# A change to a kernel

A Trainium2 kernel in raw Bass. Each change is traced through the code before it is run; then its result is given, and at the end why.

## The inputs

From the reference program:

~~~python
kernel_name = 'mk_conv_preact_d1_conv_nchw64_3bdc3f'
_drawn_inputs = setup_inputs
def setup_inputs(seed: int = 0):
    np.random.seed(seed)
    _w = jnp.asarray
    def _rec_inputs():
        import jax
        import jax.numpy as jnp
        _gk = jax.random.key(seed)
        x = -7.791e-05 + 0.5477 * jax.random.normal(jax.random.fold_in(_gk, 1), (16, 64, 256, 256), jnp.float32)
        return x
    x = _rec_inputs()
    def _L0_conv_setup():
        import jax, jax.numpy as jnp
        import numpy as np
        EPS = 0.001
        key = jax.random.key(seed)
        k1, k2 = jax.random.split(key)
        B, C, W, H = (16, 64, 256, 256)
        x = jax.random.normal(k1, (B, C, W, H), dtype=jnp.float32)
        keep = (jax.random.uniform(k2, (B, W, H)) < 0.3).astype(jnp.float32)
        x = x * keep[:, None, :, :]
        return {'x': x}
    _L0_conv_all = _L0_conv_setup()
    _L0_conv_in = {k: v for k, v in _L0_conv_all.items() if k in ()}
    del _L0_conv_all
    return {
        "x": x,
    }
def setup_inputs(seed=0):
    import zlib
    import numpy as np
    out = dict(_drawn_inputs(seed))
    spreads = {}
    factors = {}
    for name, (base, spread) in spreads.items():
        noise = np.random.default_rng([zlib.crc32(name.encode()), seed]).standard_normal(out[name].shape)
        drawn = base * np.exp(spread * noise) if base else spread * noise
        out[name] = jnp.asarray(drawn.astype(out[name].dtype))
    for name, factor in factors.items():
        out[name] = (out[name] * factor).astype(out[name].dtype)
    return out
~~~

## The kernel

This version passes the check below. Lines that stand in the diff are not repeated here, as marked.

~~~python
from contextlib import ExitStack
import concourse.bass as bass
from concourse import mybir
ALU = mybir.AluOpType
ACT = mybir.ActivationFunctionType
F32 = mybir.dt.float32
U8 = mybir.dt.uint8
I32 = mybir.dt.int32
AX_X = mybir.AxisListType.X
P = 128
GROUPS = 32
# ... lines 12 to 52 stand in the diff
            return ctx.enter_context(nc.sbuf_tensor(name, shape, dt))
        def psum(name, shape):
# ... lines 55 to 112 stand in the diff
        counted = sem("counted")
        flag_ready = sem("flag_ready")
        mask_given = sem("mask_given")
        mask_spread = sem("mask_spread")
        tile_loaded = sem("tile_loaded")
        tile_step = sem("tile_step")
# ... lines 119 to 140 stand in the diff
            for j in range(TILES):
# ... lines 142 to 181 stand in the diff
            pool.wait_ge(consts_ready, 5)
            pool.affine_select(out=unit_matrix, in_=unit_matrix, compare_op=ALU.is_equal, fill=0.0, base=0,
                               pattern=[[-1, P]], channel_multiplier=1).then_inc(consts_ready, 1)
# ... lines 185 to 233 stand in the diff
        def _(pe):
            def small(n, out_, lhsT, rhs, start=True, stop=True):
                pe.wait_ge(small_in, n)
                nc.tensor.matmul(out_, lhsT, rhs, start=start, stop=stop).then_inc(small_out, 1)
# ... lines 238 to 254 stand in the diff
                        m = u * ADDS + flushed.index(i)
# ... lines 256 to 276 stand in the diff
            V = nc.vector
            steps = [0]
            def note(ins):
                steps[0] += 1
                ins.then_inc(dve_step, 1)
                return steps[0]
# ... lines 283 to 371 stand in the diff
                if done >= 2:
# ... lines 373 to 406 stand in the diff
                link(V.reciprocal(inv_total, inv_total))
                dve.wait_ge(mask_spread, 16 * MASK_MOVES)
                def then(k, ins):
                    ins.then_inc(tile_step, 1)
                    dve.wait_ge(tile_step, k)
# ... lines 412 to 441 stand in the diff
                        tile_g(1, u, a, k + 1)
                        then(k + 2, V.tensor_scalar(tile_b, tile_a, bn_mean[:, bass.ds(u, 1)], None, ALU.subtract))
                        then(k + 3, V.tensor_tensor(tile_a, tile_b, mask[:, a, :], ALU.mult))
# ... lines 445 to 468 stand in the diff
                        tile_g(2, u, a, k + 1)
                        then(k + 2, V.tensor_scalar(tile_b, mask[:, a, :], -1.0, 1.0, ALU.mult, ALU.add))
                        dve.wait_ge(tile_stored, u * (HALVES * 16) + (a + 1) * 16)
                        then(k + 3, V.scalar_tensor_tensor(out=tile_y, in0=mask[:, a, :], scalar=all_inv[:, bass.ds(u, 1)],
                                                           in1=tile_b, op0=ALU.mult, op1=ALU.add))
                        then(k + 4, V.tensor_tensor(tile_b, tile_a, tile_y, ALU.mult))
                        then(k + 5, V.tensor_tensor(tile_y, tile_b, tile_x, ALU.add))
                        dve.sem_inc(tile_used, 1)
                        dve.sem_inc(tile_out, 1)
            dve.wait_ge(flag_ready, 1)
            any_left_out = dve.value_load(left_out[0:1, 0:1], min_val=0, max_val=B * W * H)
            with dve.If(any_left_out > 0):
                general()
            dve.nop()
def kernel(x):
    import numpy as _np
    import concourse.bacc as _bacc
    from concourse.bass_utils import run_bass_kernel_spmd as _run
    nc = _bacc.Bacc("TRN2", target_bir_lowering=False, num_devices=1)
    a = _np.ascontiguousarray(x)
    x_dram = nc.dram_tensor("in_x_dram", a.shape, mybir.dt.from_np(a.dtype), kind="ExternalInput").ap()
    out_dram = nc.dram_tensor("out_0_dram", a.shape, F32, kind="ExternalOutput").ap()
    norm_conv_kernel(nc, x_dram, out_dram)
    r = _run(nc, [{"in_x_dram": a}], core_ids=[0])
    return r.results[0]["out_0_dram"]
~~~

## The check

Each version is built for the chip and then run in the instruction-level simulator with its race detector on. The run must end, and the outputs must be finite and agree with the reference within bounds. A version can fail by a data race, a semaphore race, a deadlock, NaN or inf, wrong values, a read of memory that it has not written, or a refusal by the build. The simulator fills memory that was never written with NaN and refuses most reads of bytes that still belong to an earlier tile.

## Change 1, to the kernel above

~~~diff
--- before.py
+++ after.py
@@ -12,41 +12,37 @@
 GN_EPS = 1e-5
 BN_EPS = 1e-3
 BLK = 512
-SUB_BLOCKS = 2
-OUT_SUBS = 2
 HALVES = 2
-RING = 5
+TILE_IMAGES = 4
+RING = 10
 G_BUFS = 3
 FLUSH_BANKS = 3
 KEPT_BANKS = 4
-STORE_PARTS = 2
-STATS = 6
+TRIPLE = 3
 def norm_conv_kernel(nc: bass.Bass, x: bass.AP, out: bass.AP):
     B, C, W, H = x.shape
     UNITS = GROUPS
     UNIT_C = C // GROUPS
-    IMAGES = B // HALVES
-    Q = P // IMAGES
-    PARTS = Q // UNIT_C
-    N = W * H // PARTS
+    ROWS = P // UNIT_C
+    N = W * H // ROWS
     BLOCKS = N // BLK
-    SUB = SUB_BLOCKS * BLK
-    TILES = UNITS * HALVES
-    TILE_SUBS = N // SUB
-    UNIT_SUBS = HALVES * TILE_SUBS
-    OUT = OUT_SUBS * SUB
-    TILE_OUTS = N // OUT
-    PART = N // STORE_PARTS
-    PART_OUTS = PART // OUT
-    ROWS = P // UNIT_C
-    assert UNIT_C == 2 and SUB_BLOCKS == 2 and Q == 16 and ROWS * SUB_BLOCKS == P
-    EVERY = UNIT_SUBS // KEPT_BANKS
-    kept = [i for i in range(UNIT_SUBS) if i % EVERY == EVERY - 1]
-    flushed = [i for i in range(UNIT_SUBS) if i not in kept]
+    UNIT_TILES = B // TILE_IMAGES
+    TILES = UNITS * UNIT_TILES
+    TILE_N = TILE_IMAGES * N
+    TILE_BLOCKS = TILE_IMAGES * BLOCKS
+    UNIT_BLOCKS = B * BLOCKS
+    BLOCK_STATS = 2 * TRIPLE
+    FOLDS = 2 * BLOCKS
+    FOLD_N = BLK // 2
+    assert UNIT_C == 2 and BLOCKS == 2 and ROWS * BLOCKS == P and RING * TILE_N == 10 * 4096
+    EVERY = B // KEPT_BANKS
+    kept = [i for i in range(B) if i % EVERY == EVERY - 1]
+    flushed = [i for i in range(B) if i not in kept]
     ADDS = len(flushed)
     SMALLS = 4
-    x_rows, out_rows = (t.rearrange("b c w h -> b (c w h)").rearrange("(a i) (u q n) -> a u q i n", a=HALVES, u=UNITS, q=Q)
-                        for t in (x, out))
+    pool_images = [i for i in range(B) if i % 3 == 2]
+    act_images = [i for i in range(B) if i not in pool_images]
+    x_rows, out_rows = (t.rearrange("b c w h -> b (c w h)").rearrange("b (u p n) -> u p b n", u=UNITS, p=P) for t in (x, out))
     ctx = ExitStack()
     with ctx:
         def sb(name, shape, dt=F32):
@@ -55,58 +51,62 @@
             return ctx.enter_context(nc.psum_tensor(name, shape, F32))
         def sem(name):
             return ctx.enter_context(nc.semaphore(name))
-        slots = sb("slots", [P, RING * N])
-        g = sb("g", [P, G_BUFS, SUB])
+        slots = sb("slots", [P, RING * TILE_N])
+        g = sb("g", [P, G_BUFS, N])
         sums = sb("sums", [P, ADDS, BLK])
-        stats = sb("stats", [P, HALVES, BLOCKS * STATS])
-        mv = sb("mv", [P, HALVES, 2])
-        group_mean = sb("group_mean", [P, TILES])
-        group_rstd = sb("group_rstd", [P, TILES])
-        out_scale = sb("out_scale", [P, TILES])
-        out_bias = sb("out_bias", [P, TILES])
-        pairs = sb("pairs", [P, 9, HALVES])
-        dev, second, std, half, guess, newton, minus_mean, z, var_g = (pairs[:, i, :] for i in range(9))
-        shifted = sb("shifted", [P, HALVES])[:, :]
-        square = sb("square", [P, HALVES])[:, :]
-        col = sb("col", [P, 8])
-        z_sum, bn_std, bn_half, bn_guess, bn_newton, bn_inv, n_max, inv_total = (col[:, i:i + 1] for i in range(8))
+        stats = sb("stats", [P, 2, UNIT_BLOCKS * BLOCK_STATS])
+        group_mean = sb("group_mean", [P, UNITS * B])
+        group_rstd = sb("group_rstd", [P, UNITS * B])
+        group_bias = sb("group_bias", [P, 2, B])
+        out_scale = sb("out_scale", [P, 2, B])
+        out_bias = sb("out_bias", [P, 2, B])
+        dev = sb("dev", [P, B, FOLDS])
+        spread = sb("spread", [P, B, FOLDS])
+        by_image = sb("by_image", [P, 6, B])
+        var, std, half, guess, newton, rstd_square = (by_image[:, i, :] for i in range(6))
+        col = sb("col", [P, 11])
+        (z_sum, shifted_sum, var_sum, bn_std, bn_half, bn_guess, bn_newton, bn_inv, n_max, inv_total, bn_mean_col) = (
+            col[:, i:i + 1] for i in range(11))
         eps = sb("eps", [P, 2])
         group_avg = sb("group_avg", [P, P])
         chan_avg = sb("chan_avg", [P, P])
-        ones = sb("ones", [P, P])
         pair_sum = sb("pair_sum", [P, ROWS])
-        image_of_row = sb("image_of_row", [P, IMAGES])
-        unit_matrix = slots[:, (RING - 1) * N:(RING - 1) * N + P]
+        unit_matrix = slots[:, (RING - 1) * TILE_N:(RING - 1) * TILE_N + P]
         not_zero = sb("not_zero", [P, 2, BLK], U8)
-        n_part = sb("n_part", [P, UNIT_SUBS])
+        n_part = sb("n_part", [P, B])
         n_row = sb("n_row", [P, 1])[:, :]
         left_out = sb("left_out", [1, 1], I32)
-        tile_x, tile_a, tile_b, held, tile_y = (slots[:, i * N:(i + 1) * N] for i in range(5))
-        mask = held[:, 0:N // 2].bitcast(U8).rearrange("p (a n) -> p a n", a=HALVES)
-        mask_rows = held[:, N // 2:3 * N // 4].bitcast(U8).rearrange("p (k n) -> p k n", k=UNIT_SUBS)
-        tables = held[:, 3 * N // 4:3 * N // 4 + 6 * TILES].rearrange("p (i t) -> p i t", i=6)
-        tile_sums, first_g, first_work, with_pad, first_square, table_work = (tables[:, i, :] for i in range(6))
-        by_unit = held[:, 7 * N // 8:7 * N // 8 + 8 * UNITS].rearrange("p (i t) -> p i t", i=8)
-        total, bn_mean, bn_var, all_std, all_half, all_guess, all_newton, all_inv = (by_unit[:, i, :] for i in range(8))
-        few = held[:, 15 * N // 16:15 * N // 16 + 64]
-        n_rows, pad, has_pad, first_row = few[:, 0:2], few[:, 2:4], few[:, 4:6], few[:, 6:7]
-        n_diag = few[:, 16:16 + B].rearrange("p (a i) -> p a i", a=HALVES)
+        HALF = B // HALVES * N
+        tile_x, tile_a, tile_b, held, tile_y = (slots[:, i * HALF:(i + 1) * HALF] for i in range(5))
+        mask = held[:, 0:HALF // 2].bitcast(U8).rearrange("p (a n) -> p a n", a=HALVES)
+        mask_rows = held[:, HALF // 2:3 * HALF // 4].bitcast(U8).rearrange("p (k n) -> p k n", k=B)
+        first_g = held[:, 6144:6144 + UNITS * B]
+        first_work = held[:, 6656:6656 + UNITS * B]
+        tile_sums = held[:, 7168:7168 + UNITS * HALVES]
+        by_unit = held[:, 7232:7232 + 10 * UNITS].rearrange("p (i t) -> p i t", i=10)
+        (total, from_pad, bn_mean, bn_var, all_std, all_half, all_guess, all_newton, all_inv, both) = (
+            by_unit[:, i, :] for i in range(10))
+        few = held[:, 7680:7680 + 3 * B + 1]
+        pad, has_pad, n_image, first_row = few[:, 0:B], few[:, B:2 * B], few[:, 2 * B:3 * B], few[:, 3 * B:3 * B + 1]
         flush = [psum(f"flush{i}", [P, BLK]) for i in range(FLUSH_BANKS)]
         stay = [psum(f"stay{i}", [P, BLK]) for i in range(KEPT_BANKS)]
         small_ps = psum("small_ps", [P, BLK])
-        mean_ps, var_ps, bn_mean_ps, bn_var_ps = (small_ps[:, 0:2], small_ps[:, 2:4], small_ps[:, 4:5], small_ps[:, 5:6])
+        mean_ps, var_ps = (small_ps[:, i * B * FOLDS:(i + 1) * B * FOLDS] for i in range(2))
+        bn_mean_ps, bn_var_ps, count_ps = (small_ps[:, 128 + i:129 + i] for i in range(3))
         consts_ready = sem("consts_ready")
         matrices_ready = sem("matrices_ready")
         loaded = [sem(f"loaded{i}") for i in range(RING)]
-        stored = [[sem(f"stored{i}_{k}") for k in range(STORE_PARTS)] for i in range(RING)]
+        stored = [sem(f"stored{i}") for i in range(RING)]
         summed = sem("summed")
         dve_step = sem("dve_step")
         small_in = sem("small_in")
         small_out = sem("small_out")
+        sqrt_in = sem("sqrt_in")
         sqrt_out = sem("sqrt_out")
         rstd_ready = sem("rstd_ready")
         scale_ready = sem("scale_ready")
-        g_ready = sem("g_ready")
+        g_by_act = sem("g_by_act")
+        g_by_pool = sem("g_by_pool")
         g_summed = sem("g_summed")
         added = sem("added")
         out_ready = sem("out_ready")
@@ -119,22 +119,34 @@
         tile_used = sem("tile_used")
         tile_out = sem("tile_out")
         tile_stored = sem("tile_stored")
-        CONSTS, MATRICES = 8, 3 + Q
+        CONSTS, MATRICES = 8, 1
+        HALF_IMAGES = B // HALVES
         SUM_STEPS, SQUARE_STEPS, OUT_STEPS = 3, 4, 5
-        MASK_MOVES = UNIT_C * SUB_BLOCKS
-        def in_ring(j, first=0, n=N):
-            at = j % RING * N
-            return slots[:, at + first:at + first + n]
-        def in_dram(rows, j, first=0, n=N):
-            return rows[j % HALVES, j // HALVES, :, :, first:first + n]
-        def as_rows(v):
-            return v
+        MASK_MOVES = UNIT_C * BLOCKS
+        GENERAL_TILES = UNITS * HALVES
+        def in_ring(j):
+            at = j % RING * TILE_N
+            return slots[:, at:at + TILE_N].rearrange("p (i n) -> p i n", i=TILE_IMAGES)
+        def in_dram(rows, j):
+            i = j % UNIT_TILES * TILE_IMAGES
+            return rows[j // UNIT_TILES, :, i:i + TILE_IMAGES, :]
+        def image_in_ring(u, i):
+            return in_ring(u * UNIT_TILES + i // TILE_IMAGES)[:, i % TILE_IMAGES, :]
+        def triples(u):
+            return stats[:, u % 2, :].rearrange("p (i f t) -> p i f t", i=B, t=TRIPLE)
         def wait_for_load(engine, j):
             engine.wait_ge(loaded[j % RING], 16 * (j // RING + 1))
+        def wait_for_g(engine, u, i):
+            if i in pool_images:
+                engine.wait_ge(g_by_pool, u * len(pool_images) + pool_images.index(i) + 1)
+            else:
+                engine.wait_ge(g_by_act, u * len(act_images) + act_images.index(i) + 1)
+        def wait_for_g_buffer(engine, n):
+            if n >= G_BUFS:
+                engine.wait_ge(g_summed, (n + 1 - G_BUFS) * BLOCKS)
         def wait_for_all_stores(engine):
             for j in range(TILES - RING, TILES):
-                for k in range(STORE_PARTS):
-                    engine.wait_ge(stored[j % RING][k], 16 * (j // RING + 1))
+                engine.wait_ge(stored[j % RING], 16 * (j // RING + 1))
         block = ctx.enter_context(nc.Block())
         @block.sync
         def _(sp):
@@ -142,40 +154,39 @@
                 if j == RING - 1:
                     sp.wait_ge(matrices_ready, MATRICES)
                 if j >= RING:
-                    for k in range(STORE_PARTS):
-                        sp.wait_ge(stored[j % RING][k], 16 * (j // RING))
-                sp.dma_start(as_rows(in_ring(j)), in_dram(x_rows, j)).then_inc(loaded[j % RING], 16)
+                    sp.wait_ge(stored[j % RING], 16 * (j // RING))
+                sp.dma_start(in_ring(j), in_dram(x_rows, j)).then_inc(loaded[j % RING], 16)
             sp.wait_ge(flag_ready, 1)
             any_left_out = sp.value_load(left_out[0:1, 0:1], min_val=0, max_val=B * W * H)
             wait_for_all_stores(sp)
             with sp.If(any_left_out > 0):
                 sp.wait_ge(mask_given, 1)
                 for c in range(UNIT_C):
-                    for k in range(SUB_BLOCKS):
-                        into = mask[c * ROWS:(c + 1) * ROWS, :, :].rearrange("p a (m k n) -> p (a m) k n", k=SUB_BLOCKS, n=BLK)
-                        sp.dma_start(into[:, :, k, :],
-                                     mask_rows[k * ROWS:(k + 1) * ROWS, :, :]).then_inc(mask_spread, 16)
+                    for k in range(BLOCKS):
+                        into = mask[c * ROWS:(c + 1) * ROWS, :, :].rearrange("p a (i k n) -> p (a i) k n", k=BLOCKS, n=BLK)
+                        sp.dma_start(into[:, :, k, :], mask_rows[k * ROWS:(k + 1) * ROWS, :, :]).then_inc(mask_spread, 16)
+                def half_in_dram(rows, u, a):
+                    return rows[bass.ds(u, 1), :, a * HALF_IMAGES:(a + 1) * HALF_IMAGES, :].rearrange("o p i n -> (o p) i n")
+                def on_chip(v):
+                    return v.rearrange("p (i n) -> p i n", i=HALF_IMAGES)
                 for sweep in range(2):
                     with sp.Fori(0, UNITS) as u:
                         for a in range(HALVES):
-                            sp.wait_ge(tile_used, u * HALVES + (sweep * TILES + a + 1))
-                            sp.dma_start(as_rows(tile_x), x_rows[a, bass.ds(u, 1), :, :, :].rearrange(
-                                "o q i n -> (o q) i n")).then_inc(tile_loaded, 16)
+                            sp.wait_ge(tile_used, u * HALVES + (sweep * GENERAL_TILES + a + 1))
+                            sp.dma_start(on_chip(tile_x), half_in_dram(x_rows, u, a)).then_inc(tile_loaded, 16)
                 sp.sem_inc(tile_stored, 16)
                 with sp.Fori(0, UNITS) as u:
                     for a in range(HALVES):
-                        sp.wait_ge(tile_used, u * HALVES + (2 * TILES + a + 1))
-                        sp.dma_start(as_rows(tile_x), x_rows[a, bass.ds(u, 1), :, :, :].rearrange(
-                            "o q i n -> (o q) i n")).then_inc(tile_loaded, 16)
+                        sp.wait_ge(tile_used, u * HALVES + (2 * GENERAL_TILES + a + 1))
+                        sp.dma_start(on_chip(tile_x), half_in_dram(x_rows, u, a)).then_inc(tile_loaded, 16)
                         sp.wait_ge(tile_out, u * HALVES + (a + 1))
-                        sp.dma_start(out_rows[a, bass.ds(u, 1), :, :, :].rearrange("o q i n -> (o q) i n"),
-                                     as_rows(tile_y)).then_inc(tile_stored, 16)
-                sp.wait_ge(tile_stored, (TILES + 1) * 16)
+                        sp.dma_start(half_in_dram(out_rows, u, a), on_chip(tile_y)).then_inc(tile_stored, 16)
+                sp.wait_ge(tile_stored, (GENERAL_TILES + 1) * 16)
             sp.nop()
         @block.gpsimd
         def _(pool):
             pool.memset(unit_matrix, 1.0).then_inc(consts_ready, 1)
-            pool.memset(ones[:, :], 1.0).then_inc(consts_ready, 1)
+            pool.memset(group_avg[:, :], 1.0 / (P * FOLDS)).then_inc(consts_ready, 1)
             pool.memset(chan_avg[:, :], 0.0).then_inc(consts_ready, 1)
             pool.memset(eps[:, 0:1], GN_EPS).then_inc(consts_ready, 1)
             pool.memset(eps[:, 1:2], BN_EPS).then_inc(consts_ready, 1)
@@ -185,49 +196,56 @@
             for c in range(UNIT_C):
                 rows = slice(c * ROWS, (c + 1) * ROWS)
                 pool.wait_ge(consts_ready, 6 + c)
-                pool.memset(chan_avg[rows, rows], 1.0 / (HALVES * ROWS)).then_inc(consts_ready, 1)
+                pool.memset(chan_avg[rows, rows], 1.0 / (ROWS * B * FOLDS)).then_inc(consts_ready, 1)
             pool.wait_ge(consts_ready, CONSTS)
             for u in range(UNITS):
                 pool.wait_ge(rstd_ready, u + 1)
-                for i in range(UNIT_SUBS):
-                    n = u * UNIT_SUBS + i
-                    j = u * HALVES + i // TILE_SUBS
-                    if n >= G_BUFS:
-                        pool.wait_ge(g_summed, (n + 1 - G_BUFS) * SUB_BLOCKS)
-                    pool.tensor_scalar(g[:, n % G_BUFS, :], in_ring(j, i % TILE_SUBS * SUB, SUB),
-                                       group_mean[:, j:j + 1], group_rstd[:, j:j + 1],
-                                       ALU.subtract, ALU.mult).then_inc(g_ready, 1)
+                for i in pool_images:
+                    n = u * B + i
+                    wait_for_g_buffer(pool, n)
+                    pool.tensor_scalar(g[:, n % G_BUFS, :], image_in_ring(u, i), group_mean[:, n:n + 1],
+                                       group_rstd[:, n:n + 1], ALU.subtract, ALU.mult).then_inc(g_by_pool, 1)
             pool.nop()
         @block.scalar
         def _(act):
             act.wait_ge(consts_ready, CONSTS)
             nc.scalar.activation(bn_std, eps[:, 0:1], ACT.Sqrt).then_inc(sqrt_out, 1)
-            def square_roots(u):
-                act.wait_ge(small_out, u * SMALLS + 2)
-                nc.scalar.activation(std, var_ps, ACT.Sqrt, bias=eps[:, 0:1]).then_inc(sqrt_out, 1)
+            def normalise(u, i):
+                n = u * B + i
+                wait_for_g_buffer(act, n)
+                nc.scalar.activation(g[:, n % G_BUFS, :], image_in_ring(u, i), ACT.Identity,
+                                     bias=group_bias[:, u % 2, i:i + 1], scale=group_rstd[:, n:n + 1]).then_inc(g_by_act, 1)
+            def put_out(u, i):
+                wait_for_g(act, u, i)
+                v = image_in_ring(u, i)
+                nc.scalar.activation(v, v, ACT.Identity, bias=out_bias[:, u % 2, i:i + 1],
+                                     scale=out_scale[:, u % 2, i:i + 1]).then_inc(out_ready, 1)
+            def store(u, t):
+                j = u * UNIT_TILES + t
+                act.wait_ge(out_ready, (j + 1) * TILE_IMAGES)
+                act.dma_start(in_dram(out_rows, j), in_ring(j)).then_inc(stored[j % RING], 16)
+            for u in range(UNITS):
+                act.wait_ge(sqrt_in, u + 1)
+                nc.scalar.activation(std, var, ACT.Sqrt, bias=eps[:, 0:1]).then_inc(sqrt_out, 1)
+                act.wait_ge(rstd_ready, u + 1)
+                normalise(u, 0)
+                normalise(u, 1)
                 act.wait_ge(small_out, u * SMALLS + 4)
                 nc.scalar.activation(bn_std, bn_var_ps, ACT.Sqrt, bias=eps[:, 1:2]).then_inc(sqrt_out, 1)
-            def put_out(u):
                 act.wait_ge(scale_ready, (u + 1) * 2)
-                for a in range(HALVES):
-                    j = u * HALVES + a
-                    for k in range(TILE_OUTS):
-                        act.wait_ge(g_ready, j * TILE_SUBS + (k + 1) * OUT_SUBS)
-                        piece = in_ring(j, k * OUT, OUT)
-                        nc.scalar.activation(piece, piece, ACT.Identity, bias=out_bias[:, j:j + 1],
-                                             scale=out_scale[:, j:j + 1]).then_inc(out_ready, 1)
-                        if (k + 1) % PART_OUTS == 0:
-                            part = k // PART_OUTS
-                            act.wait_ge(out_ready, j * TILE_OUTS + k + 1)
-                            act.dma_start(in_dram(out_rows, j, part * PART, PART),
-                                          as_rows(in_ring(j, part * PART, PART))).then_inc(stored[j % RING][part], 16)
-            for u in range(UNITS):
-                square_roots(u)
-                put_out(u)
+                put_out(u, 0)
+                for i in range(2, B):
+                    if i in act_images:
+                        normalise(u, i)
+                    if (i - 1) % TILE_IMAGES == 0 and i > TILE_IMAGES:
+                        store(u, (i - 1) // TILE_IMAGES - 1)
+                    put_out(u, i - 1)
+                put_out(u, B - 1)
+                store(u, UNIT_TILES - 1)
             act.wait_ge(flag_ready, 1)
             any_left_out = act.value_load(left_out[0:1, 0:1], min_val=0, max_val=B * W * H)
             with act.If(any_left_out > 0):
-                act.wait_ge(small_in, UNITS * SMALLS + 6)
+                act.wait_ge(sqrt_in, UNITS + 1)
                 nc.scalar.activation(all_std, bn_var, ACT.Sqrt).then_inc(sqrt_out, 1)
             act.nop()
         @block.tensor
@@ -238,17 +256,16 @@
             pe.wait_ge(consts_ready, CONSTS)
             pe.wait_ge(matrices_ready, MATRICES)
             def statistics(u):
-                small(u * SMALLS + 1, mean_ps, group_avg[:, :], mv[:, :, 0])
-                small(u * SMALLS + 2, var_ps, group_avg[:, :], second)
+                small(u * SMALLS + 1, mean_ps, group_avg[:, :], triples(u)[:, :, :, 1])
+                small(u * SMALLS + 2, var_ps, group_avg[:, :], spread[:, :, :])
                 small(u * SMALLS + 3, bn_mean_ps, chan_avg[:, :], z_sum)
                 pe.wait_ge(small_in, u * SMALLS + 4)
-                for a in range(HALVES):
-                    last = nc.tensor.matmul(bn_var_ps, chan_avg[:, :], square[:, a:a + 1], start=a == 0, stop=a == 1)
-                last.then_inc(small_out, 1)
+                nc.tensor.matmul(bn_var_ps, chan_avg[:, :], var_sum, start=True, stop=False)
+                nc.tensor.matmul(bn_var_ps, chan_avg[:, :], shifted_sum, start=False, stop=True).then_inc(small_out, 1)
             def channel_sums(u):
-                for i in range(UNIT_SUBS):
-                    n = u * UNIT_SUBS + i
-                    pe.wait_ge(g_ready, n + 1)
+                for i in range(B):
+                    n = u * B + i
+                    wait_for_g(pe, u, i)
                     if i in kept:
                         bank, first, final = stay[kept.index(i)], u == 0, u == UNITS - 1
                     else:
@@ -256,21 +273,20 @@
                         bank, first, final = flush[m % FLUSH_BANKS], True, True
                         if m >= FLUSH_BANKS:
                             pe.wait_ge(added, m + 1 - FLUSH_BANKS)
-                    for k in range(SUB_BLOCKS):
+                    for k in range(BLOCKS):
                         nc.tensor.matmul(bank[k * ROWS:(k + 1) * ROWS, :], pair_sum[:, :],
                                          g[:, n % G_BUFS, k * BLK:(k + 1) * BLK],
                                          start=first, stop=final).then_inc(g_summed, 1)
             for u in range(UNITS):
                 statistics(u)
                 channel_sums(u)
-            small(UNITS * SMALLS + 1, small_ps[:, 8:9], ones[:, :], n_row)
+            small(UNITS * SMALLS + 1, count_ps, group_avg[:, :], n_row)
             pe.wait_ge(flag_ready, 1)
             any_left_out = pe.value_load(left_out[0:1, 0:1], min_val=0, max_val=B * W * H)
             with pe.If(any_left_out > 0):
-                small(UNITS * SMALLS + 2, small_ps[:, 0:HALVES], group_avg[:, :], n_rows)
-                small(UNITS * SMALLS + 3, small_ps[:, 16:16 + B], ones[:, :], few[:, 16:16 + B])
-                small(UNITS * SMALLS + 4, small_ps[:, 64:64 + UNITS], chan_avg[:, :], total)
-                small(UNITS * SMALLS + 5, small_ps[:, 128:128 + UNITS], chan_avg[:, :], total)
+                small(UNITS * SMALLS + 2, small_ps[:, 0:B], group_avg[:, :], n_part[:, :])
+                small(UNITS * SMALLS + 3, small_ps[:, 64:64 + UNITS], chan_avg[:, :], total)
+                small(UNITS * SMALLS + 4, small_ps[:, 128:128 + UNITS], chan_avg[:, :], total)
             pe.nop()
         @block.vector
         def _(dve):
@@ -283,89 +299,92 @@
             def link(ins):
                 note(ins)
                 dve.wait_ge(dve_step, steps[0])
+            def product_with_sum(out_, a, b, total_, scale=1.0):
+                return V.scalar_tensor_tensor(out=out_, in0=a, scalar=scale, in1=b, op0=ALU.mult, op1=ALU.mult, accum_out=total_)
+            def over_folds(v):
+                return v.unsqueeze(2).to_broadcast([P, B, FOLDS])
             dve.wait_ge(consts_ready, CONSTS)
             V.tensor_tensor(pair_sum[:, :], unit_matrix[:, 0:ROWS], unit_matrix[:, ROWS:P], ALU.add).then_inc(matrices_ready, 1)
-            V.tensor_reduce(image_of_row[:, :], unit_matrix.rearrange("p (q i) -> p i q", q=Q), AX_X,
-                            ALU.add).then_inc(matrices_ready, 1)
-            dve.wait_ge(matrices_ready, 2)
-            for q in range(Q):
-                V.tensor_scalar(group_avg[:, q * IMAGES:(q + 1) * IMAGES], image_of_row[:, :], 1.0 / Q, None,
-                                ALU.mult).then_inc(matrices_ready, 1)
-            dve.sem_inc(matrices_ready, 1)
-            def block_stats(j, k):
-                if k == 0:
+            def block_stats(u, k):
+                j = u * UNIT_TILES + k // TILE_BLOCKS
+                if k % TILE_BLOCKS == 0:
                     wait_for_load(dve, j)
-                last = V.bn_stats(stats[:, j % HALVES, k * STATS:(k + 1) * STATS], in_ring(j, k * BLK, BLK))
-                if k == BLOCKS - 1:
+                source = in_ring(j).rearrange("p i n -> p (i n)")[:, k % TILE_BLOCKS * BLK:(k % TILE_BLOCKS + 1) * BLK]
+                last = V.bn_stats(stats[:, u % 2, k * BLOCK_STATS:(k + 1) * BLOCK_STATS], source)
+                if k == UNIT_BLOCKS - 1:
                     last.then_inc(summed, 1)
             def add_sums(u, i):
                 at = flushed.index(i)
                 m = u * ADDS + at
-                dve.wait_ge(g_summed, (u * UNIT_SUBS + i + 1) * SUB_BLOCKS)
+                dve.wait_ge(g_summed, (u * B + i + 1) * BLOCKS)
                 if u == 0:
                     V.tensor_copy(sums[:, at, :], flush[m % FLUSH_BANKS][:, :]).then_inc(added, 1)
                 else:
                     dve.wait_ge(added, m + 1 - ADDS)
                     V.tensor_tensor(sums[:, at, :], flush[m % FLUSH_BANKS][:, :], sums[:, at, :], ALU.add).then_inc(added, 1)
-            def statistics(u):
-                at = slice(u * HALVES, (u + 1) * HALVES)
-                mean, var, rstd = mv[:, :, 0], mv[:, :, 1], group_rstd[:, at]
-                dve.wait_ge(summed, (u + 1) * HALVES)
-                note(V.bn_aggr(mv[:, 0, :], stats[:, 0, :]))
-                V.bn_aggr(mv[:, 1, :], stats[:, 1, :]).then_inc(small_in, 1)
-                dve.wait_ge(dve_step, steps[0])
-                dve.wait_ge(small_in, u * SMALLS + 1)
+            def statistics(u, meanwhile):
+                at = slice(u * B, (u + 1) * B)
+                mean, rstd, bias = group_mean[:, at], group_rstd[:, at], group_bias[:, u % 2, :]
+                means, squares = triples(u)[:, :, :, 1], triples(u)[:, :, :, 2]
+                dve.wait_ge(summed, u + 1)
+                dve.sem_inc(small_in, 1)
+                meanwhile(1)
                 dve.wait_ge(small_out, u * SMALLS + 1)
-                had_dev = note(V.tensor_tensor(dev, mean, mean_ps, ALU.subtract))
-                note(V.tensor_copy(group_mean[:, at], mean_ps))
-                note(V.tensor_scalar(minus_mean, mean_ps, -1.0, None, ALU.mult))
-                dve.wait_ge(dve_step, had_dev)
-                for a in range(HALVES):
-                    ins = V.tensor_scalar(second[:, a:a + 1], dev[:, a:a + 1], dev[:, a:a + 1], mv[:, a, 1:2], ALU.mult, ALU.add)
-                    note(ins) if a == 0 else ins.then_inc(small_in, 1)
+                link(V.tensor_reduce(mean, mean_ps.rearrange("p (i f) -> p i f", f=FOLDS), AX_X, ALU.add))
+                link(V.tensor_tensor(dev[:, :, :], means, over_folds(mean), ALU.subtract))
+                link(V.tensor_tensor(spread[:, :, :], dev[:, :, :], dev[:, :, :], ALU.mult))
+                V.scalar_tensor_tensor(out=spread[:, :, :], in0=squares, scalar=1.0 / FOLD_N, in1=spread[:, :, :],
+                                       op0=ALU.mult, op1=ALU.add).then_inc(small_in, 1)
+                meanwhile(1)
+                dve.wait_ge(small_out, u * SMALLS + 2)
+                V.tensor_reduce(var, var_ps.rearrange("p (i f) -> p i f", f=FOLDS), AX_X, ALU.add).then_inc(sqrt_in, 1)
+                dve.wait_ge(sqrt_in, u + 1)
+                had_half = note(V.tensor_scalar(half, var, GN_EPS, -0.5, ALU.add, ALU.mult))
+                meanwhile(1)
                 dve.wait_ge(sqrt_out, 2 * u + 2)
-                note(V.reciprocal(guess, std))
-                link(V.tensor_scalar(half, var_ps, GN_EPS, -0.5, ALU.add, ALU.mult))
-                for a in range(HALVES):
-                    last = note(V.tensor_scalar(newton[:, a:a + 1], half[:, a:a + 1], guess[:, a:a + 1], guess[:, a:a + 1],
-                                                ALU.mult, ALU.mult))
-                dve.wait_ge(dve_step, last)
-                for a in range(HALVES):
-                    last = note(V.tensor_scalar(rstd[:, a:a + 1], newton[:, a:a + 1], 1.5, guess[:, a:a + 1], ALU.add, ALU.mult))
-                dve.wait_ge(dve_step, last)
-                dve.sem_inc(rstd_ready, 1)
-                V.scalar_tensor_tensor(out=z, in0=dev, scalar=1.0, in1=rstd, op0=ALU.mult, op1=ALU.mult,
-                                       accum_out=z_sum).then_inc(small_in, 1)
-                for a in range(HALVES):
-                    note(V.tensor_scalar(var_g[:, a:a + 1], mv[:, a, 1:2], rstd[:, a:a + 1], rstd[:, a:a + 1], ALU.mult, ALU.mult))
-                last = note(V.tensor_tensor(minus_mean, minus_mean, rstd, ALU.mult))
+                link(V.reciprocal(guess, std))
+                link(V.tensor_tensor(newton, guess, guess, ALU.mult))
+                dve.wait_ge(dve_step, had_half)
+                link(V.tensor_tensor(newton, newton, half, ALU.mult))
+                link(V.scalar_tensor_tensor(out=rstd, in0=newton, scalar=1.5, in1=guess, op0=ALU.add, op1=ALU.mult))
+                product_with_sum(dev[:, :, :], dev[:, :, :], over_folds(rstd), z_sum).then_inc(small_in, 1)
+                V.scalar_tensor_tensor(out=bias, in0=mean, scalar=-1.0, in1=rstd, op0=ALU.mult,
+                                       op1=ALU.mult).then_inc(rstd_ready, 1)
+                link(V.tensor_tensor(rstd_square, rstd, rstd, ALU.mult))
+                link(product_with_sum(spread[:, :, :], squares, over_folds(rstd_square), var_sum, 1.0 / FOLD_N))
+                meanwhile(1)
                 dve.wait_ge(small_in, u * SMALLS + 3)
                 dve.wait_ge(small_out, u * SMALLS + 3)
-                link(V.tensor_scalar(shifted, z, bn_mean_ps, None, ALU.subtract))
-                for a in range(HALVES):
-                    ins = V.tensor_scalar(square[:, a:a + 1], shifted[:, a:a + 1], shifted[:, a:a + 1], var_g[:, a:a + 1],
-                                          ALU.mult, ALU.add)
-                    note(ins) if a == 0 else ins.then_inc(small_in, 1)
+                link(V.tensor_scalar(dev[:, :, :], dev[:, :, :], bn_mean_ps, None, ALU.subtract))
+                product_with_sum(spread[:, :, :], dev[:, :, :], dev[:, :, :], shifted_sum).then_inc(small_in, 1)
+                meanwhile(2)
                 dve.wait_ge(sqrt_out, 2 * u + 3)
                 note(V.reciprocal(bn_guess, bn_std))
                 link(V.tensor_scalar(bn_half, bn_var_ps, BN_EPS, -0.5, ALU.add, ALU.mult))
                 link(V.tensor_scalar(bn_newton, bn_half, bn_guess, bn_guess, ALU.mult, ALU.mult))
+                dve.wait_ge(rstd_ready, u + 1)
                 link(V.tensor_scalar(bn_inv, bn_newton, 1.5, bn_guess, ALU.add, ALU.mult))
-                V.tensor_scalar(out_scale[:, at], rstd, bn_inv, 1.0, ALU.mult, ALU.add).then_inc(scale_ready, 1)
-                V.tensor_scalar(out_bias[:, at], minus_mean, bn_inv, None, ALU.mult).then_inc(scale_ready, 1)
-            FIRST_ADD = BLOCKS - ADDS
+                V.tensor_scalar(out_scale[:, u % 2, :], rstd, bn_inv, 1.0, ALU.mult, ALU.add).then_inc(scale_ready, 1)
+                V.tensor_scalar(out_bias[:, u % 2, :], bias, bn_inv, None, ALU.mult).then_inc(scale_ready, 1)
+            AHEAD = 6
+            LAG = UNIT_BLOCKS - 2 * ADDS
             for u in range(UNITS):
-                for k in range(BLOCKS):
-                    block_stats(u * HALVES, k)
-                    if u and k >= FIRST_ADD:
-                        add_sums(u - 1, flushed[k - FIRST_ADD])
-                for k in range(BLOCKS):
-                    block_stats(u * HALVES + 1, k)
-                statistics(u)
+                for k in range(AHEAD if u else 0, UNIT_BLOCKS):
+                    block_stats(u, k)
+                    if u and k >= LAG and k % 2:
+                        add_sums(u - 1, flushed[(k - LAG) // 2])
+                ahead = [0]
+                def meanwhile(n):
+                    if u + 1 < UNITS:
+                        for k in range(ahead[0], ahead[0] + n):
+                            block_stats(u + 1, k)
+                    ahead[0] += n
+                statistics(u, meanwhile)
+                assert ahead[0] == AHEAD
             def count(i, done):
                 if i in kept:
                     source = stay[kept.index(i)][:, :]
-                    dve.wait_ge(g_summed, ((UNITS - 1) * UNIT_SUBS + i + 1) * SUB_BLOCKS)
+                    dve.wait_ge(g_summed, ((UNITS - 1) * B + i + 1) * BLOCKS)
                 else:
                     source = sums[:, flushed.index(i), :]
                     dve.wait_ge(added, (UNITS - 1) * ADDS + flushed.index(i) + 1)
@@ -373,34 +392,31 @@
                     dve.wait_ge(counted, done - 1)
                 V.tensor_scalar(not_zero[:, done % 2, :], source, 0.0, 0.0, ALU.not_equal, ALU.add,
                                 accum_out=n_part[:, i:i + 1]).then_inc(counted, 1)
-            for i in range(UNIT_SUBS):
+            for i in range(B):
                 if i in flushed:
                     add_sums(UNITS - 1, i)
                 if i:
                     count(i - 1, i - 1)
-            count(UNIT_SUBS - 1, UNIT_SUBS - 1)
-            dve.wait_ge(counted, UNIT_SUBS)
+            count(B - 1, B - 1)
+            dve.wait_ge(counted, B)
             V.tensor_reduce(n_row, n_part[:, :], AX_X, ALU.add).then_inc(small_in, 1)
             dve.wait_ge(small_out, UNITS * SMALLS + 1)
-            V.tensor_scalar(left_out[0:1, 0:1], small_ps[0:1, 8:9], -1.0, float(B * W * H),
+            V.tensor_scalar(left_out[0:1, 0:1], count_ps[0:1, :], -float(P * FOLDS), float(B * W * H),
                             ALU.mult, ALU.add).then_inc(flag_ready, 1)
             def general():
                 wait_for_all_stores(dve)
-                for i in range(UNIT_SUBS):
+                for i in range(B):
                     source = stay[kept.index(i)][:, :] if i in kept else sums[:, flushed.index(i), :]
                     link(V.tensor_scalar(mask_rows[:, i, :], source, 0.0, None, ALU.not_equal))
                 dve.sem_inc(mask_given, 1)
                 link(V.memset(first_row, 0.0))
                 for c in range(UNIT_C):
-                    link(V.memset(first_row[c * ROWS:c * ROWS + IMAGES, :], 1.0))
-                link(V.tensor_reduce(n_rows, n_part[:, :].rearrange("p (a m) -> p a m", a=HALVES), AX_X, ALU.add))
+                    link(V.memset(first_row[c * ROWS:c * ROWS + 1, :], 1.0))
                 dve.sem_inc(small_in, 1)
-                for a in range(HALVES):
-                    link(V.tensor_scalar(n_diag[:, a, :], image_of_row[:, :], n_rows[:, a:a + 1], None, ALU.mult))
-                dve.sem_inc(small_in, 1)
-                dve.wait_ge(small_out, UNITS * SMALLS + 3)
-                link(V.tensor_reduce(n_max, small_ps[:, 16:16 + B], AX_X, ALU.max))
-                link(V.tensor_scalar(pad, small_ps[:, 0:HALVES], -float(Q), n_max, ALU.mult, ALU.add))
+                dve.wait_ge(small_out, UNITS * SMALLS + 2)
+                link(V.tensor_scalar(n_image, small_ps[:, 0:B], float(P * FOLDS), None, ALU.mult))
+                link(V.tensor_reduce(n_max, n_image, AX_X, ALU.max))
+                link(V.tensor_scalar(pad, n_image, -1.0, n_max, ALU.mult, ALU.add))
                 link(V.tensor_scalar(has_pad, pad, 0.0, first_row, ALU.is_gt, ALU.mult))
                 link(V.tensor_scalar(pad, pad, first_row, None, ALU.mult))
                 link(V.tensor_scalar(inv_total, n_max, float(B), 1.0, ALU.mult, ALU.max))
@@ -412,30 +428,37 @@
                 def column(table, u, a):
                     return table[:, bass.ds(u * HALVES + a, 1)]
                 def tile_g(sweep, u, a, k):
-                    dve.wait_ge(tile_loaded, u * (HALVES * 16) + (sweep * TILES + a + 1) * 16)
-                    then(k, V.tensor_scalar(tile_a, tile_x, column(group_mean, u, a), column(group_rstd, u, a),
-                                            ALU.subtract, ALU.mult))
+                    dve.wait_ge(tile_loaded, u * (HALVES * 16) + (sweep * GENERAL_TILES + a + 1) * 16)
+                    for i in range(HALF_IMAGES):
+                        at = bass.ds(u * B + (a * HALF_IMAGES + i), 1)
+                        last = V.tensor_scalar(tile_a[:, i * N:(i + 1) * N], tile_x[:, i * N:(i + 1) * N], group_mean[:, at],
+                                               group_rstd[:, at], ALU.subtract, ALU.mult)
+                    then(k, last)
+                def images_of(v):
+                    return v.rearrange("p (u i) -> p u i", i=B)
+                def over_units(v):
+                    return v.unsqueeze(1).to_broadcast([P, UNITS, B])
                 def over_batch(first):
-                    for a in range(HALVES):
-                        halves = (t.rearrange("p (u a) -> p u a", a=HALVES)[:, :, a] for t in (with_pad, first, tile_sums))
-                        to, f, s = halves
-                        link(V.scalar_tensor_tensor(out=to, in0=f, scalar=pad[:, a:a + 1], in1=s, op0=ALU.mult, op1=ALU.add))
-                    both = with_pad.rearrange("p (u a) -> p u a", a=HALVES)
-                    link(V.tensor_tensor(total, both[:, :, 0], both[:, :, 1], ALU.add))
+                    link(V.tensor_tensor(images_of(first_work), images_of(first), over_units(pad), ALU.mult))
+                    link(V.tensor_reduce(from_pad, images_of(first_work), AX_X, ALU.add))
+                    halves = tile_sums.rearrange("p (u a) -> p u a", a=HALVES)
+                    link(V.tensor_tensor(both, halves[:, :, 0], halves[:, :, 1], ALU.add))
+                    link(V.tensor_tensor(total, both, from_pad, ALU.add))
                     dve.sem_inc(small_in, 1)
                 dve.sem_inc(tile_used, 1)
                 with dve.Fori(0, UNITS) as u:
                     for a in range(HALVES):
                         k = u * (HALVES * SUM_STEPS) + a * SUM_STEPS
                         tile_g(0, u, a, k + 1)
-                        then(k + 2, V.tensor_copy(column(first_g, u, a), tile_a[:, 0:1]))
+                        then(k + 2, V.tensor_copy(first_g[:, bass.ds(u * B + a * HALF_IMAGES, HALF_IMAGES)],
+                                                  tile_a.rearrange("p (i n) -> p i n", n=N)[:, :, 0]))
                         then(k + 3, V.scalar_tensor_tensor(out=tile_b, in0=tile_a, scalar=1.0, in1=mask[:, a, :], op0=ALU.mult,
                                                            op1=ALU.mult, accum_out=column(tile_sums, u, a)))
                         dve.sem_inc(tile_used, 1)
                 over_batch(first_g)
-                dve.wait_ge(small_out, UNITS * SMALLS + 4)
-                link(V.tensor_scalar(bn_mean, small_ps[:, 64:64 + UNITS], float(HALVES * ROWS), inv_total, ALU.mult, ALU.mult))
-                BEFORE = TILES * SUM_STEPS
+                dve.wait_ge(small_out, UNITS * SMALLS + 3)
+                link(V.tensor_scalar(bn_mean, small_ps[:, 64:64 + UNITS], float(ROWS * B * FOLDS), inv_total, ALU.mult, ALU.mult))
+                BEFORE = GENERAL_TILES * SUM_STEPS
                 with dve.Fori(0, UNITS) as u:
                     for a in range(HALVES):
                         k = u * (HALVES * SQUARE_STEPS) + (a * SQUARE_STEPS + BEFORE)
@@ -445,24 +468,23 @@
                         then(k + 4, V.scalar_tensor_tensor(out=tile_b, in0=tile_a, scalar=1.0, in1=tile_a, op0=ALU.mult,
                                                            op1=ALU.mult, accum_out=column(tile_sums, u, a)))
                         dve.sem_inc(tile_used, 1)
-                for a in range(HALVES):
-                    f, w = (t.rearrange("p (u a) -> p u a", a=HALVES)[:, :, a] for t in (first_g, first_work))
-                    link(V.tensor_tensor(w, f, bn_mean, ALU.subtract))
-                link(V.tensor_tensor(first_square, first_work, first_work, ALU.mult))
-                over_batch(first_square)
-                dve.wait_ge(small_out, UNITS * SMALLS + 5)
-                link(V.tensor_scalar(bn_var, small_ps[:, 128:128 + UNITS], float(HALVES * ROWS), inv_total, ALU.mult, ALU.mult))
+                link(V.tensor_tensor(images_of(first_g), images_of(first_g), bn_mean.unsqueeze(2).to_broadcast([P, UNITS, B]),
+                                     ALU.subtract))
+                link(V.tensor_tensor(first_g, first_g, first_g, ALU.mult))
+                over_batch(first_g)
+                dve.wait_ge(small_out, UNITS * SMALLS + 4)
+                link(V.tensor_scalar(bn_var, small_ps[:, 128:128 + UNITS], float(ROWS * B * FOLDS), inv_total, ALU.mult, ALU.mult))
                 link(V.tensor_scalar(bn_var, bn_var, BN_EPS, None, ALU.add))
-                dve.sem_inc(small_in, 1)
+                dve.sem_inc(sqrt_in, 1)
                 dve.wait_ge(sqrt_out, 2 * UNITS + 2)
                 link(V.reciprocal(all_guess, all_std))
                 link(V.tensor_tensor(all_newton, all_guess, all_guess, ALU.mult))
                 link(V.tensor_tensor(all_newton, all_newton, bn_var, ALU.mult))
                 link(V.tensor_scalar(all_newton, all_newton, -0.5, 1.5, ALU.mult, ALU.add))
                 link(V.tensor_tensor(all_inv, all_newton, all_guess, ALU.mult))
-                for a in range(HALVES):
-                    link(V.tensor_tensor(mask[:, a, 0:1], mask[:, a, 0:1], has_pad[:, a:a + 1], ALU.max))
-                BEFORE += TILES * SQUARE_STEPS
+                firsts = mask.rearrange("p a (i n) -> p (a i) n", n=N)[:, :, 0]
+                link(V.tensor_tensor(firsts, firsts, has_pad, ALU.max))
+                BEFORE += GENERAL_TILES * SQUARE_STEPS
                 with dve.Fori(0, UNITS) as u:
                     for a in range(HALVES):
                         k = u * (HALVES * OUT_STEPS) + (a * OUT_STEPS + BEFORE)
~~~

### Trace

1. The hunks in diff order.
 - Constants: RING 5→10, `TILE_IMAGES = 4`; N = 65536/64 = 1024, TILE_N = 4096, TILES = 128, UNIT_BLOCKS = 32, FOLDS = 4, FOLD_N = 256. `kept` = 3, 7, 11, 15, so ADDS = 12. Pool images are 2, 5, 8, 11, 14. DRAM views become `u p b n`.
 - Buffers: `stats` (two units), `dev`, `spread`, per-image tables; `held` is carved anew; small_ps columns 0:64, 64:128, 128, 129, 130.
 - Semaphores: one `stored` per slot; new `sqrt_in`, `g_by_act`, `g_by_pool`; MATRICES = 1.
 - SP: loads of four images; general path in halves.
 - Pool: builds group_avg; normalises five images.
 - ACT: normalises eleven images, puts out and stores.
 - PE: wider statistics, per-image sums.
 - DVE: triples read directly, six blocks ahead, general path per image.

2. Space in SBUF, bytes per partition. slots 163840, g 12288, sums 24576, stats 1536, group_mean and group_rstd 4096, three [2,16] tables 384, dev and spread 512, by_image 384, col and eps 52, two matrices 1024, pair_sum 256, not_zero 1024, and n_part, n_row, left_out 72. The total is 210044. The Trainium skill's SBUF page gives about 208 KiB usable. The margin of about 2,800 also covers rounding of the small tensors. PSUM stays at 3+4+1 = 8 banks.

3. Start-up. Five pool memsets (unit_matrix, group_avg, chan_avg, two eps) bring consts_ready to 5; affine_select makes 6; the two chan_avg blocks make 8 = CONSTS. DVE writes pair_sum, matrices_ready becomes 1, and the load of slot 9, which holds unit_matrix, waits for it. The removed image_of_row has no remaining reader; the removed `ones` is replaced by group_avg in the count matmul.

4. Do the statistics mean the same? Each bn_stats of 512 gives six values, viewed as two triples of 256. Fields 1 and 2 are used as mean and count times variance. The printed old code shows only `bn_aggr` consuming them, and the Trainium skill does not say the field order; 1/FOLD_N fits a summed square. group_avg = 1/(128·4) and the reduction over four folds give the image mean. spread = M2/256 + dev² gives the variance. chan_avg = 1/(64·16·4), and bn_var sums `var_sum` and `shifted_sum` in one start/stop pair. half = -(var+eps)/2 and guess·(1.5+half·guess²) is the Newton step. bias = -mean·rstd, and out_bias = bias·bn_inv, equal to the old product. Values agree, given the field order.

5. Are shapes legal? mean_ps [128,64] receives rhs [128,16,4]: 64 columns, step 3 throughout, so equal count. The printed lines do not show whether the builder compares shape ranks; nothing in them demands equality beyond the count. The `over_folds` broadcasts are step-0 inputs with [P,16,4] outputs. DVE takes at most one PSUM tensor per instruction, and Pool touches SBUF only.

6. Can meanwhile blocks overwrite live stats? Unit u+1 writes stats[(u+1)%2], last used by unit u-1. PE read it before small_out 4(u-1)+1, which DVE awaited; DVE's last read, the var_sum product, is linked. The calls total 1+1+1+1+2 = 6, and the next loop starts at k=6, except u=0 at k=0. `summed` fires only on k=31, once per unit, after all earlier blocks on the in-order DVE queue.

7. DVE's chain. mean, dev and spread are each linked; the last spread writer increments small_in. var increments sqrt_in and DVE waits for it before half. had_half is awaited before newton·half. rstd is linked before the z_sum product and the bias. bias increments rstd_ready, so Pool and ACT see mean, rstd and bias complete; DVE waits rstd_ready before out_bias reads bias. dev is awaited by small_in 4u+3. spread is rewritten only after small_out 4u+2. small_in counts 4u+1..4u+4 are each separated by a small_out or sqrt_out wait. No gap remains here.

8. The small bank. The bn_mean matmul starts after small_in 4u+3, behind DVE's var reduction. ACT reads bn_var_ps, and DVE reads it only after sqrt_out 2u+3. The next mean matmul needs small_in 4(u+1)+1, behind the linked bn_half. No two engines meet in that bank.

9. g buffers with two writers. For n≥3 the writer waits g_summed ≥ 2(n-2), so image n-3 has been consumed. n=3 needs 2, n=17 needs 30, n=511 needs 1018. PE waits g_by_pool or g_by_act by index: image 14 of unit 0 needs pool count 5, image 15 needs act count 11. Each counter has a single engine incrementing.

10. Can ACT's order deadlock? normalise(u,1) needs g_summed through image 14 of u-1; that unit's adds all run in DVE's loop u before statistics(u). normalise(u,6) needs image 3 summed, itself an ACT image issued earlier. put_out(u,2) needs Pool image 2, which needs the previous unit's image 15. With image 3's flush uninvolved, later flush images wait for add_sums(u) in DVE's loop u+1: k = 9, 11 … 31 give indices 0…11. Those blocks need tiles up to 4u+7, whose slots were freed by tiles up to 4u-3, unit u-1, already issued by ACT before unit u. The ahead tile 4u+4 needs store 4u-6, unit u-2. No cycle.

11. Stores: i=5 stores tile 0 after put_outs 0..3, i=9 tile 1, i=13 tile 2, the end tile 3; out_ready ≥ 4(j+1) matches. The put_out overwrites x in place only after scale_ready (all bn_stats done) and wait_for_g (Pool's read done). The reload waits stored. out_scale[u%2] is rewritten in unit u after sqrt_out 2u+2, behind ACT's unit u-1 in its FIFO, so unit u-2's readers are finished.

12. Count: 16 images·128·512 = 1048576 = B·W·H; count_ps is the total/512, an exact power of two, multiplied back by -512. left_out should be 0 here, save for rare exact cancellation.

13. The general path must still build. held offsets: first_g 6144–6656, first_work to 7168, sums to 7232, by_unit to 7552, few 7680–7729, below 8192. PE's small_in +2, +3, +4 meet three DVE increments; sqrt_in reaches 33, sqrt_out 66 = 2·32+2. tile_used and tile_loaded use GENERAL_TILES = 64 and agree. has_pad and firsts are both [P,16].

14. The riskiest new accesses are the direct reads of bn_stats triples, on PE and DVE; `dve.wait_ge(summed, u + 1)` followed by small_in closes their order. What stays open is the field order and the builder's view of 3-D matmul operands. No fault was found, so a pass is forecast.

Verdict before the run: it passes the check (chance of passing: 79 in 100).

### Result

The version passed the check. It also gave the right result on a Trainium2 chip.

## Why change 1 passed

A near version deadlocked:

~~~text
DeadlockException: Deadlock detected!
simulate(): machine quiescent with 22 timeline(s) still parked — deadlock:
  Core 0: DVE waits for an instruction of its own.
  The program has branches, so an instruction said to be still to come may never run.
  Core 0: DVE is stuck at I-5369 (TensorScalarPtr, kernel.py:342): sqrt_in (Sem126) is 2 and must be >= 3. DVE I-5485 (TensorReduce, kernel.py:340) would add 1, but comes 81 instructions after this wait, on the same engine; 30 more instructions would add to it.
  Core 0: PE is stuck at I-3050 (Matmult, kernel.py:255): small_in (Sem124) 
~~~

From that version to this one:

~~~diff
--- before.py
+++ after.py
@@ -226,5 +226,5 @@
                 act.dma_start(in_dram(out_rows, j), in_ring(j)).then_inc(stored[j % RING], 16)
             for u in range(UNITS):
-                act.wait_ge(sqrt_in, 2 * u + 1)
+                act.wait_ge(sqrt_in, u + 1)
                 nc.scalar.activation(std, var, ACT.Sqrt, bias=eps[:, 0:1]).then_inc(sqrt_out, 1)
                 act.wait_ge(rstd_ready, u + 1)
@@ -246,5 +246,5 @@
             any_left_out = act.value_load(left_out[0:1, 0:1], min_val=0, max_val=B * W * H)
             with act.If(any_left_out > 0):
-                act.wait_ge(sqrt_in, 2 * UNITS + 1)
+                act.wait_ge(sqrt_in, UNITS + 1)
                 nc.scalar.activation(all_std, bn_var, ACT.Sqrt).then_inc(sqrt_out, 1)
             act.nop()
@@ -339,5 +339,5 @@
                 dve.wait_ge(small_out, u * SMALLS + 2)
                 V.tensor_reduce(var, var_ps.rearrange("p (i f) -> p i f", f=FOLDS), AX_X, ALU.add).then_inc(sqrt_in, 1)
-                dve.wait_ge(sqrt_in, 2 * u + 1)
+                dve.wait_ge(sqrt_in, u + 1)
                 had_half = note(V.tensor_scalar(half, var, GN_EPS, -0.5, ALU.add, ALU.mult))
                 meanwhile(1)
~~~

The tightest place is `sqrt_in`, the new semaphore by which DVE passes `var` to ACT. Per unit exactly one instruction raises it: `V.tensor_reduce(var, ...).then_inc(sqrt_in, 1)`. The waits `act.wait_ge(sqrt_in, u + 1)` and `dve.wait_ge(sqrt_in, u + 1)` ask for that many: 1 at u=0, 2 at u=1, 32 at u=31. The increment stands before DVE's own wait, so each is met.

The near version asked both engines for `2 * u + 1`. At u=0 that is 1 and passes. At u=1 it is 3, while two reductions have given 2, as the message says: "sqrt_in (Sem126) is 2 and must be >= 3". The next TensorReduce that would add 1, I-5485, lies 81 instructions behind the blocked wait on the same engine, so DVE waits on itself. ACT's wait has the same threshold and could not pass either. PE is parked on `small_in`; the message is cut there, but DVE is what raises `small_in`, so PE is likely stuck as a consequence.

The rule comes from the code and the message: a cumulative wait may not exceed the increments issued before it when the only later ones sit behind it on the waiting engine. The other handshakes, on `g_summed`, `added`, `stored` and `small_in`, balance in the same way.

The trace in hindsight. The forecast was right. 

Step 7 decided the place the near version broke: "var increments sqrt_in and DVE waits for it before half". It gave the order but ran no thresholds per unit; the count appears only in step 13, "sqrt_in reaches 33", which is 32 reductions plus one general increment. Step 10's search for a cycle dealt with buffers, tiles and stores and left `sqrt_in` out. Its numbers recount correctly, as do the 210044 bytes of step 2.

Step 4 guessed the field order of `bn_stats`, and step 5 left open the 3-D matmul operand; the pass and the correct chip result settle both for these shapes. The general path in step 13 was built; nothing printed shows it executed.

To carry over. When a change adds a semaphore with cumulative thresholds, count the increments per loop trip and evaluate every wait at the second trip as well as the first, since a wrong multiplier such as `2 * u + 1` agrees with `u + 1` at u=0.
